# Graph network layer: edge messages summed into gated, residual node features

A Trainium2 kernel in raw Bass, and a series of changes to it. Each change is traced through the code, then its result is given.

Five engine streams run side by side and are ordered only by counted semaphores. An edge phase walks NG groups of four edge tiles: node rows are gathered and normalised, TensorE transposes and multiplies them, VectorE forms the products, and ScalarE empties PSUM into one of two `msg` halves, which SP stores to the DRAM table `messages`. A node phase then walks NM macros of 1024 nodes: Pool gathers each macro's message rows into `mg`, TensorE transposes the normalised node rows, applies the skip weights and adds the gathered rows through the one-hot `hot`. ScalarE applies Tanh and Silu to the sums, VectorE finishes the gate and the residual, and SP stores the result. When a count read at run time exceeds CAP, a second branch repeats the node phase over all messages.

## The inputs

The reference program's inputs, by name, type and shape:

~~~text
x: float32 [100000, 160]
src: int32 [25000]
dst: int32 [25000]
edge_attr_3: float32 [25000, 3]
edge_attr_64: float32 [25000, 64]
L0_gnn_W_skip0: float32 [64, 96]
L0_gnn_W_skip1: float32 [32, 32]
L0_gnn_W_nl0: float32 [64, 64]
L0_gnn_W_nl1: float32 [32, 32]
L0_gnn_W_fc1: float32 [64, 64]
L0_gnn_W_fc2: float32 [64, 224]
L0_gnn_W_out_s: float32 [96, 96]
L0_gnn_W_out_v: float32 [128, 32]
~~~

## The kernel

This version passes the check below. Parts that the changes do not touch are left out, as marked.

~~~python
from contextlib import ExitStack
import concourse.bass as bass
from concourse import mybir
ALU = mybir.AluOpType
ACT = mybir.ActivationFunctionType
F32 = mybir.dt.float32
F16 = mybir.dt.float16
BF16 = mybir.dt.bfloat16
I32 = mybir.dt.int32
AX_X = mybir.AxisListType.X
P = 128
EPS = 1e-5
def gnn_layer(nc, x, src, dst, edge_vec, edge_feat_t, w_skip0, w_skip1, w_nl0, w_nl1,
              w_fc1, w_fc2, w_out_s, w_out_v, out):
    N, F = x.shape
    S = w_skip0.shape[0]
    V = w_skip1.shape[0]
    SG = w_skip0.shape[1]
    W = w_fc2.shape[1]
    Z = SG + 3 * V
    assert (S, V, F, SG, W) == (64, 32, 160, 96, 224)
    ET, NT = src.shape
    GE = 4
    NG = NT // GE
    EF = w_fc1.shape[0]
    assert NT % GE == 0 and NG % 2 == 0
    G = 8
    MN = P * G
    NM = -(-N // MN)
    LAST_P = (N - (NM - 1) * MN) // G
    assert N % G == 0
    BPM = G // 2
    NB = NM * BPM
    CAP = P // 2
    BR, BLOCK, BATCH = 20, 10, 5
    W_EVEN, W_ODD, SHARE, ROUND = 2.0 ** 4, 2.0 ** -12, 2.0 ** 16, 1.5 * 2.0 ** 23
    assert NT % BR == 0 and BR == 2 * BLOCK and BLOCK * ET < 2048 and ET * NT < 2 ** 15
    MW = 200
    LOCAL, NODE = Z, Z + 1
    TU = SG + 6 * V
    TS = 256
    messages = nc.dram_tensor("messages", (1 + ET * NT, MW), F32).ap()
    with ExitStack() as ctx:
        def sb(name, shape, dt=F32):
            return ctx.enter_context(nc.sbuf_tensor(name, shape, dt))
        def sem(name):
            return ctx.enter_context(nc.semaphore(name))
# ... lines 48 to 108 left out
        D = 4
# ... lines 110 to 113 left out
        U, XU = 4, 8
        LV = 16
        SEED = 1597463007.0
# ... lines 117 to 125 left out
        with ExitStack() as msg_ctx:
            def sb_msg(name, shape, dt=F32):
                return msg_ctx.enter_context(nc.sbuf_tensor(name, shape, dt))
# ... lines 129 to 144 left out
            cr_b = sb_msg("cr_b", [ET, GE, 3, V])
            tpt = sb_msg("tpt", [P, 2, 3 * ET])
        RC = 10
        NC = NT // RC
        CREDIT = 2 * RC
        again = sb("again", [ET, 2, RC, MW])
        rel = sb("rel", [ET, 2, RC])
        macro_base = sb("macro_base", [ET, 1])
        iota_key = sb("iota_key", [ET, MN])
        key_hot = sb("key_hot", [ET, 2, MN])
        mg = sb("mg", [P, U, BPM, MW])
        hot = sb("hot", [P, 2, BPM, P])
        nt = sb("nt", [P, 2, 5 * P])
        warm = sb("warm", [P, 1])
        sg = sb("sg", [P, 2, 4, V])
        ob = sb("ob", [P, U, G, F])
        s_in = sem("s_in")
        s_pad = sem("s_pad")
        s_w = sem("s_w")
        s_clr = sem("s_clr")
        s_const = sem("s_const")
        s_gp_steps = sem("s_gp_steps")
        s_dve_steps = sem("s_dve_steps")
        s_tab = sem("s_tab")
        s_sqrt = sem("s_sqrt")
        s_wready = sem("s_wready")
        s_row0 = sem("s_row0")
        s_held = sem("s_held")
        s_warm = sem("s_warm")
        b_hot = sem("b_hot")
        b_pre = sem("b_pre")
        b_rank = sem("b_rank")
        b_off = sem("b_off")
        b_slot = sem("b_slot")
        b_split = sem("b_split")
        b_share = sem("b_share")
        b_dec = sem("b_dec")
        b_empty = sem("b_empty")
        b_const = sem("b_const")
        b_tab = sem("b_tab")
        b_rows_sb = sem("b_rows_sb")
        b_most = sem("b_most")
        b_fin = sem("b_fin")
        b_free = sem("b_free")
        b_last = sem("b_last")
        b_table = sem("b_table")
        e_idx = sem("e_idx")
        e_x = [sem(f"e_x{b}") for b in range(D)]
        e_f = [sem("e_f0"), sem("e_f1")]
        e_dot = sem("e_dot")
        e_cross = sem("e_cross")
        e_hu = sem("e_hu")
        e_fix = sem("e_fix")
        e_sums = sem("e_sums")
        e_var = sem("e_var")
# ... lines 200 to 235 left out
        ROWS = ("rows 0", "rows 1", "rows 2", "rows 3")
        ROOT, INDEX, OPEN, ROUNDS = "root", "index", "open", "rounds"
# ... lines 238 to 260 left out
        def wait(eng, s, value):
            if not (isinstance(value, int) and value <= 0):
                eng.wait_ge(s, value)
        def earlier(q, b, depth, per):
            return q // depth * per if isinstance(q, int) else (q - b) * (per // depth)
        def edge_tiles(eng, body):
            def round_b(q):
                for k in range(BR):
                    body(q * BR + k, k, q)
# ... lines 270 to 273 left out
        def tile_exists(t):
            return not isinstance(t, int) or 0 <= t < NT
        def groups(eng, body):
# ... lines 277 to 282 left out
            for q in range(D * (loops + 1), NG + 3):
                body(q, q % D)
        def within(q):
            return not isinstance(q, int) or 0 <= q < NG
        def chunks(eng, body):
            with eng.Fori(0, NC // 2) as r:
                body(2 * r, 0)
                body(2 * r + 1, 1)
        def macros(eng, body):
# ... lines 292 to 297 left out
            for i in range(XU + XU * full, NM):
                body(i, i % XU)
        def macro_exists(i):
            return not isinstance(i, int) or 0 <= i < NM
        with ExitStack() as psum_ctx:
            def ps(name, shape, dt=F32):
                return psum_ctx.enter_context(nc.psum_tensor(name, shape, dt))
            bank = [ps(f"bank{i}", [P, 1024]) for i in range(4)]
            p_cnt = [bank[0][0:ET, 512 * j:512 * j + NB] for j in range(2)]
            p_tab = [bank[1][:, 0:NB], bank[2][:, 0:NB]]
            p_t = bank[0][:, 0:(GE + 1) * P].rearrange("p (t c) -> p t c", c=P)[:, :, 0:ET]
            p_h = bank[0][:, 0:2 * ET]
            p_w = bank[1][0:ET, :].rearrange("p (t c) -> p t c", c=TS)[:, :, 0:W]
            p_x = bank[2][0:ET, :].rearrange("p (t c) -> p t c", c=TS)[:, :, 0:F]
            p_xs = p_x[:, :, 0:S]
            p_xv = p_x[:, :, S:F].rearrange("p t (i k) -> p t i k", i=3)
            p_m = bank[3][0:ET, 0:2 * (V + Z)].rearrange("p (t c) -> p t c", c=V + Z)
            p_tt = bank[3][:, 512:512 + 3 * ET]
            p_tt_odd = bank[2][:, 0:3 * ET]
            def turned(p, t):
                return p_tt_odd if isinstance(p, int) and p == NG - 1 and t % 2 == 1 else p_tt
            def copies(p, t):
                return GE * p + t - 1 if isinstance(p, int) and p == NG - 1 and t > 0 else GE * p + t
            q_t = [bank[h][:, 0:5 * P] for h in range(2)]
            q_z = [bank[2 + h][:, :].rearrange("p (t c) -> p t c", c=TS) for h in range(2)]
            block = psum_ctx.enter_context(nc.Block())
            @block.sync
            def _(sp):
                sp.dma_start(src_i[:], src).then_inc(s_in, 16)
                sp.dma_start(vec[:], edge_vec).then_inc(s_in, 16)
                sp.wait_ge(s_pad, 1)
                sp.dma_start(dst_i[0:ET, :], dst).then_inc(s_in, 16)
                sp.wait_ge(s_clr, 1)
                for to, of in weight_loads:
                    sp.dma_start(to, of).then_inc(s_w, 16)
                sp.dma_start(messages[0:1, :], row0[:, :]).then_inc(s_row0, 16)
                def store_half(p, b, j):
                    sp.wait_ge(e_fix, p + 1 + j)
                    rows = messages[bass.ds((p * GE + 2 * j) * ET + 1, 2 * ET), :]
                    sp.dma_start(rows.rearrange("(t p) c -> p t c", p=ET), msg[:, b, 2 * j:2 * j + 2, 0:MW]
                                 ).then_inc(e_st[b], 16)
                def store_msgs(p, b):
                    sp.wait_ge(e_fix, p + 1)
                    rows = messages[bass.ds(p * (GE * ET) + 1, GE * ET), :]
                    sp.dma_start(rows.rearrange("(t p) c -> p t c", p=ET), msg[:, b, :, 0:MW]).then_inc(e_st[b], 16)
                def load_f(q, c):
                    wait(sp, e_h1, q - 1)
                    sp.dma_start(ef[:, c, :], edge_feat_t[bass.ds(q * (2 * EF), 2 * EF), :]).then_inc(e_f[c], 16)
                load_f(0, 0)
                def round_e(q, b):
                    if within(q + 1):
                        load_f(q + 1, 1 - b % 2)
                    if isinstance(q, int) and q - 3 == NG - 1:
                        store_half(q - 3, 1 - b % 2, 0)
                        store_half(q - 3, 1 - b % 2, 1)
                    elif within(q - 3):
                        store_msgs(q - 3, 1 - b % 2)
                def nodes(n, every, parts=(*ROWS, ROOT, INDEX, OPEN, ROUNDS)):
                    def load_x(i, u):
                        rows = x[bass.ds(i * MN, MN), :].rearrange("(p g) f -> p g f", g=G)
                        sp.dma_start(xb[:, u, :, :], rows).then_inc(n.x[u], 16)
                    def load_last(u):
                        rows = x[(NM - 1) * MN:N, :].rearrange("(p g) f -> p g f", g=G)
                        sp.dma_start(xb[0:LAST_P, u, :, :], rows).then_inc(n.x[u], 16)
                    def store_o(i, u):
                        sp.wait_ge(n.res, i + 1)
                        if isinstance(i, int) and i == NM - 1:
                            rows = out[(NM - 1) * MN:N, :].rearrange("(p g) f -> p g f", g=G)
                            sp.dma_start(rows, ob[0:LAST_P, u % U, :, :]).then_inc(n.st[u % U], 16)
                        else:
                            rows = out[bass.ds(i * MN, MN), :].rearrange("(p g) f -> p g f", g=G)
                            sp.dma_start(rows, ob[:, u % U, :, :]).then_inc(n.st[u % U], 16)
                    if OPEN in parts:
                        for i in range(XU):
                            load_x(i, i)
                    if ROUNDS not in parts:
                        return
                    def round_n(i, u):
                        if macro_exists(i - 1):
                            store_o(i - 1, (u + 7) % XU)
                        if isinstance(i, int) and i + 7 == NM - 1:
                            load_last((u + 7) % XU)
                        elif macro_exists(i + 7) and macro_exists(i - 1):
                            load_x(i + 7, (u + 7) % XU)
                        if every:
                            def chunk(k, b):
                                sp.wait_ge(r_used, RC * (i * NC + k - 1) + CREDIT)
                                rows = messages[bass.ds(k * (RC * ET) + 1, RC * ET), :]
                                sp.dma_start(again[:, b, :, :], rows.rearrange("(t p) c -> p t c", p=ET)
                                             ).then_inc(r_m[b], 16)
                            chunks(sp, chunk)
                    macros(sp, round_n)
                    store_o(NM - 1, (NM - 1) % XU)
                    for u in range(U):
                        sp.wait_ge(n.st[u], 16 * len(range(u, NM, U)))
                nodes(main, False, (OPEN,))
                groups(sp, round_e)
                nodes(main, False, (ROUNDS,))
                sp.wait_ge(b_fin, 1)
                with sp.If(sp.value_load(most_i[0:1, 0:1]) > CAP):
                    nodes(redo, True)
            @block.gpsimd
            def _(pool):
# ... lines 401 to 423 left out
                def scales(q, b):
                    pool.wait_ge(e_var, q + 1)
                    pool.tensor_tensor(e_rstd[:, b, :], e_sum[:, b, 4, :], neg_half[0:ET, 0:GE], ALU.pow).then_inc(e_pw, 1)
# ... lines 427 to 461 left out
                def round_e(q, b):
                    if within(q + 3):
                        gathers(q + 3, (b + 3) % D)
                    if within(q + 2):
                        scales(q + 2, (b + 2) % D)
                    if within(q - 1):
                        p = q - 1
                        h = hat[:, bass.ds(p * GE, GE), :]
                        pool.wait_ge(e_w4xv, p + 1)
                        wait(pool, e_tp, p)
                        pool.tensor_tensor(cr_a[:, :, 0:2, :], w4xv[:, :, 1:3, :],
                                           h[:, :, 2:4].unsqueeze(3).to_broadcast((ET, GE, 2, V)), ALU.mult)
                        pool.tensor_tensor(cr_a[:, :, 2, :], w4xv[:, :, 0, :],
                                           h[:, :, 1:2].to_broadcast((ET, GE, V)), ALU.mult).then_inc(e_gp, 1)
                def nodes(n, every):
                    def fetch(i, u):
                        m = u % U
                        wait(pool, n.z, 2 * (i - U) + 2)
                        pool.wait_ge(n.idx, i + 1)
                        pool.sem_inc(s_held, 1)
                        for k in range(BPM):
                            pool.indirect_dma_start(mg[:, m, k, :], None, messages[:, :],
                                                    bass.IndirectOffsetOnAxis(ap=slot_m[:, m, k:k + 1], axis=0)
                                                    ).then_inc(n.g[m], 16)
                    if not every:
                        fetch(0, 0)
                        fetch(1, 1)
                    def round_n(i, u):
                        if macro_exists(i + 2) and not every:
                            fetch(i + 2, (u + 2) % XU)
                    macros(pool, round_n)
                groups(pool, round_e)
                pool.wait_ge(b_fin, 1)
                pool.wait_ge(s_row0, 16)
                pool.wait_ge(e_st[0], 16 * (NG // 2))
                pool.wait_ge(e_st[1], 16 * (NG // 2 + 1))
                nodes(main, False)
                pool.wait_ge(b_fin, 1)
                with pool.If(pool.value_load(most_i[0:1, 0:1]) > CAP):
                    pool.iota(iota_i[:], pattern=[[1, 4], [G, P]], base=0, channel_multiplier=0).then_inc(r_iota, 1)
                    nodes(redo, True)
            @block.vector
            def _(dve):
                steps = [0]
                def link(ins):
                    steps[0] += 1
                    ins.then_inc(s_dve_steps, 1)
                    dve.wait_ge(s_dve_steps, steps[0])
# ... lines 510 to 517 left out
                def rows_of(q, b):
                    wait(dve, e_x[b], earlier(q, b, D, 64))
                    dve.tensor_copy(dst_g[:, b, :], dst_i[:, bass.ds(q * GE, GE)]).then_inc(e_idx, 1)
                for q in range(D):
                    rows_of(q, q)
# ... lines 523 to 533 left out
                link(dve.tensor_scalar(weight[:], odd[:], W_ODD - W_EVEN, W_EVEN, ALU.mult, ALU.add))
                def layer_norm(rows, stat, sums, chain, base, done):
                    for t in range(rows.shape[1]):
                        last = dve.bn_stats(stat[:, t, :], rows[:, t, :])
# ... lines 538 to 548 left out
                def shift(bias, sums, rstd):
                    return dve.scalar_tensor_tensor(out=bias, in0=sums[:, 2, :], scalar=-0.5, in1=rstd,
                                                    op0=ALU.mult, op1=ALU.mult)
                def shift_e(q, b):
                    dve.wait_ge(e_pw, q + 1)
                    shift(e_bias[:, b, :], e_sum[:, b, :, :], e_rstd[:, b, :]).then_inc(e_ln, 1)
                def stats_e(q, b):
                    dve.wait_ge(e_x[b], earlier(q, b, D, 64) + 64)
                    wait(dve, e_norm, q - D + 1)
                    layer_norm(xg[0:ET, b, :, :], e_stat[:, b, :, :], e_sum[:, b, :, :], e_sums, 3 * q, e_var)
                dve.memset(empty[:, 0, :], 0.0)
                link(dve.memset(empty[:, 1, :], 0.5))
                def bins_of(t, k):
                    wait(dve, b_tab, t - BR + 1)
                    dve.tensor_scalar(bin_hot[:, k, :], iota_bin[0:ET, :], bin_of[:, bass.ds(t, 1)],
                                      weight[:, bass.ds(t, 1)], ALU.is_equal, ALU.mult).then_inc(b_hot, 1)
                for t in range(4):
                    bins_of(t, t)
# ... lines 567 to 611 left out
                link(dve.tensor_tensor(hat[:, :, 0:3], vec[:], vec_r[:, :].unsqueeze(2).to_broadcast((ET, NT, 3)), ALU.mult))
                dve.tensor_copy(hat[:, :, 3], hat[:, :, 0]).then_inc(s_tab, 1)
                dve.wait_ge(s_tab, 2)
                dve.wait_ge(s_w, 16 * len(weight_loads))
# ... lines 616 to 656 left out
                def products(p, c):
# ... lines 658 to 665 left out
                    dve.tensor_tensor(w4xv[:], w[:, :, W - V:W].unsqueeze(2).to_broadcast((ET, GE, 3, V)),
                                      p_xv, ALU.mult).then_inc(e_w4xv, 1)
                    dve.tensor_tensor(xvh[:], h3.to_broadcast((ET, GE, 3, V)), p_xv, ALU.mult).then_inc(e_dot, 1)
                    parts = tp[:, c, :, SG:SG + 6 * V].rearrange("p t (i k) -> p t i k", i=3)
                    dve.tensor_tensor(tp[:, c, :, :].rearrange("p t (j k) -> p t j k", j=2)[:, :, :, 0:S],
# ... lines 671 to 681 left out
                    dve.tensor_tensor(cr_b[:, :, 1:3, :], w4xv[:, :, 0:2, :],
                                      h[:, :, 2:4].unsqueeze(3).to_broadcast((ET, GE, 2, V)), ALU.mult).then_inc(e_cross, 1)
                    dve.wait_ge(e_dot, 3 * p + 3)
                    dve.tensor_tensor(tp[:, c, :, S:S + V], dot[:, 1, :, :],
# ... lines 686 to 690 left out
                def complete(p, c):
                    h3 = hat[:, bass.ds(p * GE, GE), 0:3].unsqueeze(3).to_broadcast((ET, GE, 3, V))
                    v = msg[:, c, :, SG:Z].rearrange("p t (i k) -> p t i k", i=3)
                    dve.wait_ge(e_msb, 2 * p + 2)
                    wait(dve, e_fix, p)
                    dve.tensor_tensor(hu[:], msg[:, c, :, Z:Z + V].unsqueeze(2).to_broadcast((ET, GE, 3, V)), h3,
                                      ALU.mult).then_inc(e_hu, 1)
                    dve.wait_ge(e_hu, p + 1)
                    dve.tensor_tensor(v, v, hu[:], ALU.add)
                    dve.tensor_copy(msg[:, c, :, LOCAL:NODE + 1], place_of[:, bass.ds(p * GE, GE), :]).then_inc(e_fix, 1)
                def complete_half(p, c, j):
                    two = slice(2 * j, 2 * j + 2)
                    h3 = hat[:, bass.ds(p * GE + 2 * j, 2), 0:3].unsqueeze(3).to_broadcast((ET, 2, 3, V))
                    v = msg[:, c, two, SG:Z].rearrange("p t (i k) -> p t i k", i=3)
                    dve.wait_ge(e_msb, 2 * p + 1 + j)
                    dve.wait_ge(e_fix, p + j)
                    dve.tensor_tensor(hu[:, two, :, :], msg[:, c, two, Z:Z + V].unsqueeze(2).to_broadcast((ET, 2, 3, V)),
                                      h3, ALU.mult).then_inc(e_hu, 1)
                    dve.wait_ge(e_hu, p + 1 + j)
                    dve.tensor_tensor(v, v, hu[:, two, :, :], ALU.add)
                    dve.tensor_copy(msg[:, c, two, LOCAL:NODE + 1], place_of[:, bass.ds(p * GE + 2 * j, 2), :]
                                    ).then_inc(e_fix, 1)
                def round_e(q, b):
                    if within(q + 1):
                        shift_e(q + 1, (b + 1) % D)
                    if within(q + 2):
                        stats_e(q + 2, (b + 2) % D)
                    if within(q + 4):
                        rows_of(q + 4, b)
                    if isinstance(q, int) and q - 3 == NG - 1:
                        complete_half(q - 3, (b + 1) % 2, 0)
                        complete_half(q - 3, (b + 1) % 2, 1)
                        nodes(main, False, (ROOT,))
                    elif within(q - 3):
                        complete(q - 3, (b + 1) % 2)
                    if within(q - 1):
                        products(q - 1, (b + 1) % 2)
                    if isinstance(q, int) and q == 0:
                        table()
                    if isinstance(q, int) and q in (NG - 6, NG - 4, NG - 2, NG):
                        nodes(main, False, (ROWS[(q - NG + 6) // 2],))
                    if isinstance(q, int) and q == NG + 2:
                        nodes(main, False, (OPEN,))
                def nodes(n, every, parts=(*ROWS, ROOT, INDEX, OPEN, ROUNDS)):
                    def stats_n(i, u, first=0, last=G):
                        if first == 0:
                            dve.wait_ge(n.x[u], earlier(i, u, XU, 16) + 16)
                        for g in range(first, last):
                            done = dve.bn_stats(n_stat[:, u // U, u % U * G + g, :], xb[:, u, g, :])
                        if last == G and (u % U == U - 1 or isinstance(i, int) and i == NM - 1):
                            done.then_inc(n.root, 1)
                    def level(i, u):
                        return (i - u) * (LV // U) + u // U * LV
                    def spread(i, u):
                        b, base = u // U, level(i, u)
# ... lines 746 to 767 left out
                    def seed(i, u):
                        b, base = u // U, level(i, u)
                        wait(dve, n.norm, 2 * (i - U))
                        dve.wait_ge(n.root, base + 5)
                        dve.tensor_scalar(n_rstd[:, b, :].bitcast(I32), n_seed[:, b, :], -1.0, SEED, ALU.mult,
# ... lines 773 to 819 left out
                    def places(i):
                        def chunk(k, b):
                            c = i * NC + k
                            dve.wait_ge(r_m[b], (c + (2 if b == 0 else 1)) // 2 * 16 if isinstance(c, int)
                                        else (c + (2 if b == 0 else 1)) * 8)
                            dve.tensor_scalar(rel[:, b, :], again[:, b, :, NODE], macro_base[:, :], None,
# ... lines 826 to 857 left out
                    def round_n(i, u):
                        before, after = (u + 7) % XU, (u + 1) % XU
                        j, w = i + 2, (u + 2) % XU
                        extract = u % U == 2 and macro_exists(j)
                        s, v = i + 6, (u + 6) % XU
                        measure = macro_exists(s) and macro_exists(i - 2)
                        if macro_exists(i - 1):
                            gate(i - 1, before, 1)
                        if extract:
                            spread(j, w)
                        if extract:
                            squares(j, w)
                        if macro_exists(i - 1):
                            residual(i - 1, before)
                        if extract:
                            variance(j, w)
                        if macro_exists(i + 1) and not every:
                            hot_n(i + 1, after, 0)
                            if extract:
                                halve(j, w)
                            hot_n(i + 1, after, 1)
                        elif extract:
                            halve(j, w)
                        if extract:
                            seed(j, w)
                            if measure:
                                stats_n(s, v, 0, 1)
                            root_a(j, w, 0)
                            if measure:
                                stats_n(s, v, 1, 2)
                            root_b(j, w, 0)
                            if measure:
                                stats_n(s, v, 2, 3)
                            root_c(j, w, 0)
                            if measure:
                                stats_n(s, v, 3, 4)
                            root_a(j, w, 1)
                            if measure:
                                stats_n(s, v, 4, 5)
                            root_b(j, w, 1)
                            if measure:
                                stats_n(s, v, 5, 6)
                            root_c(j, w, 1)
                            if measure:
                                stats_n(s, v, 6, 7)
                            root_a(j, w, 2)
                            if measure:
                                stats_n(s, v, 7, 8)
                            root_b(j, w, 2)
                            root_c(j, w, 2)
                        elif measure:
                            stats_n(s, v)
                        if every:
                            places(i)
                        gate(i, u, 0)
                        if extract:
                            shift_n(j, w)
# ... lines 915 to 928 left out
            def _(act):
# ... lines 930 to 940 left out
                def tile_b(t, k, q):
                    if k % BATCH < BATCH - 1:
# ... lines 943 to 949 left out
                        act.activation(slot_v[:, r, :], off_slot[:, s, :], ACT.Relu, bias=row_no[:, r:r + 1],
                                       scale=neg_row[:, r:r + 1]).then_inc(b_slot, 1)
                    if isinstance(t, int) and t == BR - 1:
                        norm_e(0, 0, range(GE))
                edge_tiles(act, tile_b)
                act.wait_ge(b_tab, NT)
                for r in range(2):
                    last = act.activation(tab_row[:, r, :], p_tab[r], ACT.Copy, scale=unit_of_slot[:, 0:1])
                last.then_inc(b_rows_sb, 1)
                def round_e(q, b):
                    c = b % 2
                    def take(t):
                        p = q - 2
                        if within(p):
                            act.wait_ge(e_tt, GE * p + t + 1)
                            wait(act, e_m, GE * p + t - 1)
                            act.activation(tpt[:, t % 2, :], turned(p, t), ACT.Copy).then_inc(e_ttsb, 1)
                    def put(p, c, j):
                        if within(p):
                            act.wait_ge(e_m, GE * p + 2 * j + 2)
                            if j == 0:
                                wait(act, e_st[c], earlier(p, c, 2, 16))
                            act.activation(msg[:, c, 2 * j:2 * j + 2, :], p_m, ACT.Copy).then_inc(e_msb, 1)
                    if within(q):
                        act.wait_ge(e_t, q + 1)
                        wait(act, e_xs, q - 1)
                        act.activation(ht[:, c, :, :], p_t, ACT.Copy).then_inc(e_ht, 1)
                    put(q - 3, 1 - c, 1)
                    take(0)
                    if within(q):
                        act.wait_ge(e_h1, q + 1)
                        wait(act, e_w, q)
                        act.activation(hid[:], p_h, ACT.Relu).then_inc(e_hid, 1)
                    take(1)
                    if within(q + 1):
                        norm_e(q + 1, (b + 1) % D, range(0, 2))
                    take(2)
                    put(q - 2, c, 0)
                    if within(q + 1):
                        norm_e(q + 1, (b + 1) % D, range(2, 4))
                    take(3)
                    if within(q):
                        act.wait_ge(e_w, q + 1)
                        wait(act, e_tp, q - 1)
                        act.activation(w_sb[:, c, :, :], p_w, ACT.Copy).then_inc(e_wsb, 1)
                    if isinstance(q, int) and q == NG - 6:
                        nodes(main, False, (INDEX,))
                    if isinstance(q, int) and q == NG + 2:
                        nodes(main, False, (OPEN,))
                def nodes(n, every, parts=(*ROWS, ROOT, INDEX, OPEN, ROUNDS)):
                    def norm(i, u, h, tiles=range(4)):
                        if 0 in tiles:
                            act.wait_ge(n.ln, i - u % U + U)
                            wait(act, n.t, 2 * (i - 2) + h + 1)
                        for t in tiles:
                            c = u % U * G + 4 * h + t
                            last = act.activation(nn[:, u % 2, h, :, t], xb[:, u, 4 * h + t, :], ACT.Relu,
                                                  bias=n_bias[:, u // U, c:c + 1], scale=n_rstd[:, u // U, c:c + 1])
                        if 3 in tiles:
                            last.then_inc(n.norm, 1)
                    def evacuate(i, h):
                        act.wait_ge(n.t, 2 * i + h + 1)
                        wait(act, n.z, 2 * i + h - 1)
                        act.activation(nt[:, h, :], q_t[h], ACT.Relu).then_inc(n.ht, 1)
                    def gates(i, u, h):
                        if h == 0:
                            wait(act, n.st[u % U], earlier(i, u % U, U, 16))
                        act.wait_ge(n.z, 2 * i + h + 1)
                        wait(act, n.mul, 2 * i + h - 1)
                        act.activation(sg[:, h, :, :], q_z[h][:, :, S:SG], ACT.Tanh, scale=0.5).then_inc(n.sg, 1)
                        act.activation(ob[:, u % U, 4 * h:4 * h + 4, 0:S], q_z[h][:, :, 0:S], ACT.Silu).then_inc(n.fs, 1)
                    def rows_of(i, u):
                        m = u % U
                        wait(act, n.g[m], earlier(i, m, U, 64))
                        act.activation(slot_m[:, m, :], slots_i[:, bass.ds(i * BPM, BPM)], ACT.Copy).then_inc(n.idx, 1)
                    if INDEX in parts and not every:
                        act.wait_ge(b_fin, 1)
                        for i in range(U):
                            rows_of(i, i)
                    if OPEN in parts:
                        if not every:
                            act.activation(warm[:], ones[:], ACT.Silu).then_inc(s_warm, 1)
                        norm(0, 0, 0)
                        norm(0, 0, 1)
                    if ROUNDS not in parts:
                        return
                    evacuate(0, 0)
                    def round_n(i, u):
                        if macro_exists(i + 1):
                            norm(i + 1, (u + 1) % XU, 0, (0, 1))
                        if macro_exists(i - 1):
                            gates(i - 1, (u + 7) % XU, 1)
                        evacuate(i, 1)
                        if macro_exists(i + 1):
                            norm(i + 1, (u + 1) % XU, 0, (2, 3))
                            norm(i + 1, (u + 1) % XU, 1, (0, 1))
                        gates(i, u, 0)
                        if macro_exists(i + 1):
                            evacuate(i + 1, 0)
                            norm(i + 1, (u + 1) % XU, 1, (2, 3))
                        if macro_exists(i + 4) and not every:
                            rows_of(i + 4, (u + 4) % XU)
                    macros(act, round_n)
                    gates(NM - 1, (NM - 1) % XU, 1)
                groups(act, round_e)
                nodes(main, False, (ROUNDS,))
                act.wait_ge(b_fin, 1)
                with act.If(act.value_load(most_i[0:1, 0:1]) > CAP):
                    nodes(redo, True)
            @block.tensor
            def _(pe):
                pe.wait_ge(b_hot, 1)
                for o in (*p_cnt, *p_tab):
                    pe.matmul(o, zeros_h[0:ET, 0:o.shape[0]], zeros_h[0:ET, :], start=True, stop=False,
                              skip_group_check=True)
                def count(k, tri, of, stop=False):
                    return pe.matmul(p_cnt[k % 2], tri[:], bin_hot[:, of % BR, :], start=False, stop=stop,
                                     skip_group_check=True)
                def table(t, k, q):
                    if k % BLOCK == 0:
                        wait(pe, b_empty, 2 * q + k // BLOCK - 1)
                    if k % BATCH == BATCH - 1:
                        pe.wait_ge(b_last, BR // BATCH * q + k // BATCH + 1)
                    else:
                        pe.wait_ge(b_slot, (BR - BR // BATCH) * q + k - k // BATCH + 1)
                    closing = isinstance(t, int) and t >= NT - 2 * BLOCK and k % BLOCK == BLOCK - 1
                    pe.matmul(p_tab[k // BLOCK % 2], slot_v[:, k % BLOCK, :], bin_hot[:, k, :], start=False, stop=closing,
                              skip_group_check=True).then_inc(b_tab, 1)
# ... lines 1078 to 1097 left out
                TURN = (0, SG, SG + P)
                def turn_rows(q, c):
# ... lines 1100 to 1102 left out
                    for t in range(GE):
                        pe.transpose(p_t[:, t, :], hn[:, c, 0:P, t], idt)
                    pe.transpose(p_t[:, GE, :], hn[:, c, P:F, :], idt).then_inc(e_t, 1)
                turn_rows(0, 0)
                def round_e(q, b):
                    p, c = q - 2, b % 2
                    def turn(t, p=p, c=c):
                        if not within(p):
                            return
                        if t == 0:
                            pe.wait_ge(e_tp, p + 1)
                        wait(pe, e_ttsb, copies(p, t))
                        for i in range(3):
                            last = pe.transpose(turned(p, t)[:, i * ET:(i + 1) * ET], tp[:, c, t, TURN[i]:TURN[i] + P], idt)
                        last.then_inc(e_tt, 1)
                    def project(t):
                        if not within(p):
                            return
                        pe.wait_ge(e_ttsb, GE * p + t + 1)
                        if isinstance(p, int) and p + t == 0:
                            pe.wait_ge(s_wready, 1)
                        if t % 2 == 0:
                            wait(pe, e_msb, 2 * p + t // 2)
                        a = tpt[:, t % 2, :]
                        pe.matmul(p_m[:, t % 2, 0:SG], a[0:SG, 0:ET], wo_s[:], start=(t % 2 == 0), stop=True,
                                  skip_group_check=True)
                        pe.matmul(p_m[:, t % 2, SG:SG + 2 * V], a[:, ET:2 * ET], wo_v[:], start=False, stop=True,
                                  skip_group_check=True)
                        last = pe.matmul(p_m[:, t % 2, SG + 2 * V:Z + V], a[:, 2 * ET:3 * ET], wo_u[:],
                                         start=False, stop=True, skip_group_check=True)
                        last.then_inc(e_m, 1)
# ... lines 1134 to 1172 left out
                groups(pe, round_e)
                pe.wait_ge(e_msb, 2 * NG)
                def nodes(n, every):
                    def turn(i, u, h):
                        pe.wait_ge(n.norm, 2 * i + h + 1)
                        wait(pe, n.ht, 2 * i + h - 1)
                        for t in range(4):
                            pe.transpose(q_t[h][:, t * P:(t + 1) * P], nn[:, u % 2, h, 0:P, t], ident[:])
                        pe.transpose(q_t[h][:, 4 * P:5 * P], nn[:, u % 2, h, P:F, :], ident[:]).then_inc(n.t, 1)
                    def skip(i, h):
                        z = q_z[h]
                        pe.wait_ge(n.ht, 2 * i + h + 1)
                        wait(pe, n.mul, 2 * i + h - 1)
                        for t in range(4):
                            pe.matmul(z[:, t, 0:F], nt[:, h, t * P:(t + 1) * P], wsk_a[:], start=(t % 2 == 0),
                                      stop=False, skip_group_check=True)
                            if t % 2 == 1:
                                j = t // 2
                                pe.matmul(z[:, 2 * j:2 * j + 2, F:Z], nt[:, h, 4 * P:5 * P],
                                          wsk_z[:, 2 * V * j:2 * V * j + 2 * V],
                                          start=False, stop=every, skip_group_check=True)
                    def add(i, u, h):
                        pe.wait_ge(n.hot, i + 1)
                        for t in (0, 2, 1, 3):
                            slots = slice(CAP * (t // 2), CAP * (t // 2) + CAP)
                            pair = 2 * h + t % 2
                            last = pe.matmul(q_z[h][:, t, 0:Z], hot[slots, u % 2, pair, :], mg[slots, u % U, pair, 0:Z],
                                             start=False, stop=True, skip_group_check=True)
                        last.then_inc(n.z, 1)
                    def add_every(i):
                        def chunk(k, b):
                            for t in range(RC):
                                pe.wait_ge(n.hot, (i * NC + k) * RC + t + 1)
                                for g in range(G):
                                    last = pe.matmul(q_z[g // 4][:, g % 4, 0:Z], key_hot[:, t % 2, g * P:g * P + P],
                                                     again[:, b, t, 0:Z], start=False, stop=True, skip_group_check=True)
                                last.then_inc(r_used, 1)
                        chunks(pe, chunk)
                        for h in range(2):
                            pe.matmul(q_z[h][:, 0, 0:Z], zeros_w[:], again[:, 0, 0, 0:Z], start=False, stop=True,
                                      skip_group_check=True).then_inc(n.z, 1)
                    turn(0, 0, 0)
                    def round_n(i, u):
                        opens = isinstance(i, int) and i == 0
                        turn(i, u, 1)
                        skip(i, 0)
                        if not every and not opens:
                            add(i, u, 0)
                        if macro_exists(i + 1):
                            turn(i + 1, (u + 1) % XU, 0)
                        skip(i, 1)
                        if not every and opens:
                            add(i, u, 0)
                        if every:
                            add_every(i)
                        else:
                            add(i, u, 1)
                    macros(pe, round_n)
                nodes(main, False)
                pe.wait_ge(b_fin, 1)
                with pe.If(pe.value_load(most_i[0:1, 0:1]) > CAP):
                    pe.sem_inc(r_used, CREDIT)
                    nodes(redo, True)
_WEIGHTS = ["W_skip0", "W_skip1", "W_nl0", "W_nl1", "W_fc1", "W_fc2", "W_out_s", "W_out_v"]
def _swap(a, rows, cols):
    import numpy as _np
    n = a.shape[0]
# ... lines 1240 to 1256 left out
def kernel(**inputs):
# ... lines 1258 to 1262 left out
    args = [nc.dram_tensor(n, a.shape, _mybir.dt.from_np(a.dtype), kind="ExternalInput").ap()
            for n, a in arrays.items()]
    out = nc.dram_tensor("out_0_dram", arrays["x"].shape, _mybir.dt.float32, kind="ExternalOutput").ap()
# ... lines 1266 to 1269 left out
~~~

## The check

Each version is built for the chip and then run in the instruction-level simulator with its race detector on. The run must end, and the outputs must be finite and agree with the reference within bounds. A version can fail by a data race (a PSUM bank conflict among them), a semaphore race, a deadlock, NaN or inf, wrong values, a read of memory that it has not written, or a refusal by the build. The simulator fills memory that was never written with NaN and refuses most reads of bytes that still belong to an earlier tile.

## Change 1, to the kernel above

~~~diff
--- before.py
+++ after.py
@@ -1027,18 +1027,16 @@
                         for i in range(U):
                             rows_of(i, i)
                     if OPEN in parts:
-                        if not every:
-                            act.activation(warm[:], ones[:], ACT.Silu).then_inc(s_warm, 1)
                         norm(0, 0, 0)
                         norm(0, 0, 1)
                     if ROUNDS not in parts:
                         return
                     evacuate(0, 0)
                     def round_n(i, u):
+                        if macro_exists(i - 1):
+                            gates(i - 1, (u + 7) % XU, 1)
                         if macro_exists(i + 1):
                             norm(i + 1, (u + 1) % XU, 0, (0, 1))
-                        if macro_exists(i - 1):
-                            gates(i - 1, (u + 7) % XU, 1)
                         evacuate(i, 1)
                         if macro_exists(i + 1):
                             norm(i + 1, (u + 1) % XU, 0, (2, 3))
~~~

On ScalarE, the warm-up Silu that wrote warm and incremented s_warm is removed, and in round_n gates(i - 1, ..., 1) moves ahead of the first half of norm(i + 1, ..., 0). Two things are to be checked: whether the n.z and n.mul counts that gates awaits can be reached without that norm having run, and whether no remaining instruction depends on s_warm or warm.

`gates(i - 1, (u + 7) % XU, 1)` awaits `n.z` at 2i and `n.mul` at 2i - 2. `add(i - 1, ..., 1)` raises `n.z` to 2i. Ahead of it TensorE has `turn(i, ..., 0)`, which asks `n.norm` for 2i + 1, and `skip(i - 1, 1)`, which asks `n.ht` for 2i and `n.mul` for the same 2i - 2. ScalarE issued that norm and `evacuate(i - 1, 1)` one round earlier. The call passed over is `norm` with tiles (0, 1); its only increment stands under `if 3 in tiles:`, so it signals nothing that another engine could await. Its waits on `n.ln` and `n.t` move with it, and `gates` never touches `nn`.

The removed activation wrote the Silu of `ones[:]` into `warm[:]`. The functions behind it, `norm`, `evacuate`, `gates` and `rows_of`, await `n.ln`, `n.t`, `n.z`, `n.mul`, `n.st` and `n.g`, and take no operand from `warm`; no printed line awaits `s_warm`. What a Silu leaves behind is an active table; the Trainium skill's ScalarE page says a compiler pass puts a load before every activation that needs one, so `gates` keeps its Silu and Tanh.

Verdict: it passes the check.

Result: the version passed the check.

## Change 2, to the kernel above

~~~diff
--- before.py
+++ after.py
@@ -1042,9 +1042,9 @@
                         evacuate(i, 1)
                         if macro_exists(i + 1):
                             norm(i + 1, (u + 1) % XU, 0, (2, 3))
-                            norm(i + 1, (u + 1) % XU, 1, (0, 1))
                         gates(i, u, 0)
                         if macro_exists(i + 1):
+                            norm(i + 1, (u + 1) % XU, 1, (0, 1))
                             evacuate(i + 1, 0)
                             norm(i + 1, (u + 1) % XU, 1, (2, 3))
                         if macro_exists(i + 4) and not every:
@@ -1111,9 +1111,9 @@
                             return
                         if t == 0:
                             pe.wait_ge(e_tp, p + 1)
-                        wait(pe, e_ttsb, copies(p, t))
+                        wait(pe, e_ttsb, GE * p + t)
                         for i in range(3):
-                            last = pe.transpose(turned(p, t)[:, i * ET:(i + 1) * ET], tp[:, c, t, TURN[i]:TURN[i] + P], idt)
+                            last = pe.transpose(p_tt[:, i * ET:(i + 1) * ET], tp[:, c, t, TURN[i]:TURN[i] + P], idt)
                         last.then_inc(e_tt, 1)
                     def project(t):
                         if not within(p):
~~~

On TensorE, turn now always writes p_tt and waits for e_ttsb at GE * p + t, and on ScalarE a part of norm(i + 1, ..., 1) moves behind gates(i, u, 0). Two things are to be checked: whether add(i, u, 0) can raise n.z for gates without that norm part, and whether take reads the region that turn wrote for every group and tile.

The moved call is `norm(i + 1, (u + 1) % XU, 1, (0, 1))`, whose only increment stands under `if 3 in tiles:`, so it signals nothing. `add(0, 0, 0)` follows `turn(1, 1, 0)`, which needs `n.norm` at 3, and `skip(0, 1)`, which needs `n.ht` at 2; ScalarE issues both sources ahead of `gates(0, 0, 0)`. Later adds `add(i, u, 0)` need no norm or evacuation newer than the previous round's. That place holds.

`take` still copies from `turned(p, t)`, which for an int p equal to NG - 1 and odd t is `p_tt_odd`, `bank[2][:, 0:3 * ET]`. The unrolled tail of `groups` reaches q = NG + 1, so p = NG - 1. There `turn` writes tile 1 into `p_tt` and raises `e_tt`; `take(1)` copies bank[2], where `p_x` has its columns, and raises `e_ttsb` to GE * p + 2. That count admits `turn(2)`, which overwrites the uncopied transpose. Tile 3 is misread likewise. `project` multiplies the wrong `tpt[:, 1, :]`, and `put` and `store_half` carry it on. All counts are met, so the run ends, with 2 * ET wrong messages summed into node rows.

Verdict: it gives wrong values.

Result: the version gave wrong values.

~~~text
output 0 (100000, 160): relative error 1.266e-01 (under 2e-2 is asked for); farthest at (85954, 124): 4804.19482421875 for -898.0047607421875
~~~

## Change 3, to the kernel above

~~~diff
--- before.py
+++ after.py
@@ -1213,16 +1213,13 @@
                                       skip_group_check=True).then_inc(n.z, 1)
                     turn(0, 0, 0)
                     def round_n(i, u):
-                        opens = isinstance(i, int) and i == 0
                         turn(i, u, 1)
                         skip(i, 0)
-                        if not every and not opens:
+                        if not every:
                             add(i, u, 0)
                         if macro_exists(i + 1):
                             turn(i + 1, (u + 1) % XU, 0)
                         skip(i, 1)
-                        if not every and opens:
-                            add(i, u, 0)
                         if every:
                             add_every(i)
                         else:
~~~

TensorE's first node round loses its special case, so add(0, 0, 0) is issued right after skip(0, 0), ahead of turn(1, 1, 0) and skip(0, 1), as in later rounds. Two things are to be checked: whether n.hot can reach 1 without anything that turn or skip would signal afterwards, and whether q_z[0] accumulates the same groups under the same start flags.

`add` awaits `n.hot` at 1 in either position. Of the two calls it now precedes, `skip(0, 1)` carries no increment and `turn(1, 1, 0)` raises `n.t` to 3. ScalarE awaits that 3 in `evacuate(1, 0)` and `norm(3, ..., 0)`, both queued behind `gates(0, 0, 0)`, which awaits `n.z` at 1, the count that this very add raises. What those two lead to therefore already came after the add. Upstream, `fetch(0, 0)` drops its `n.z` wait, since 2 * (0 - 4) + 2 is negative, and needs `n.idx` at 1, supplied in the edge phase by the INDEX part.

`q_z[0]` is bank[2]; with TS = 256, tiles 0 and 1 share one 2 KiB PSUM bank and tiles 2 and 3 the next. `skip(0, 0)` starts at t = 0 and t = 2, once per bank, and fills columns 0:F and F:Z; `add` covers 0:Z with `start=False`. The displaced calls write bank[0] and bank[3]. The PSUM page of the Trainium skill limits a start's clearing to its own bank, so bank[2] accumulates the same terms.

Verdict: it passes the check.

Result: the version passed the check.
